# A change to a kernel

A Trainium2 kernel in Tile for eight cores. Each change is traced through the code before it is run; then its result is given, and at the end why.

## The inputs

From the reference program:

~~~python
kernel_name = 'mk_flamingo_gated_d1_seqx_r4_173103'
~~~

The reference program's inputs, by name, type and shape, before any split over the cores:

~~~text
x: bfloat16 [32, 112, 256]
ctx_1024: bfloat16 [32, 375, 256]
g_xattn: bfloat16 [1]
g_ffn: bfloat16 [1]
L0_xattn_Wq: bfloat16 [64, 256]
L0_xattn_bq: bfloat16 [64]
L0_xattn_Wk: bfloat16 [64, 256]
L0_xattn_bk: bfloat16 [64]
L0_xattn_Wv: bfloat16 [256, 256]
L0_xattn_bv: bfloat16 [256]
L0_ffn_Wr: bfloat16 [256, 8]
L0_ffn_norm_w: bfloat16 [8, 256]
L0_ffn_Wg: bfloat16 [8, 256, 512]
L0_ffn_Wu: bfloat16 [8, 256, 512]
L0_ffn_Wd: bfloat16 [8, 512, 256]
L0_ffn_f_norm: bfloat16 [256]
L0_ffn_fWg: bfloat16 [256, 128]
L0_ffn_fWu: bfloat16 [256, 128]
L0_ffn_fWd: bfloat16 [128, 256]
~~~

## The kernel

This version passes the check below.

~~~python
from concourse import mybir, masks
import concourse.bass as bass
ACT = mybir.ActivationFunctionType
OP = mybir.AluOpType
AX = mybir.AxisListType
F32 = mybir.dt.float32
BF = mybir.dt.bfloat16
NB, S, D, SK, E, F = 4, 112, 256, 375, 8, 512
T = NB * S
KJ, KP = 3, 125
CAP = 1024.0
GROUPS = [list(range(8))]
def input_shard_spec():
    ax = ("core_a", "core_b", "hbm")
    return {"x": (ax, None, None), "ctx_1024": (ax, None, None)}
def kernel(tc, ins, outs):
    nc = tc.nc
    out = outs[0]
    pid = nc.vector.partition_id()
    v, a, g, t, sy = nc.vector, nc.scalar, nc.gpsimd, nc.tensor, nc.sync
    with tc.sbuf_pool(name="c", bufs=1) as cp, tc.sbuf_pool(name="w", bufs=2) as wp, tc.psum_pool(
        name="ps", bufs=1
    ) as pp:
        def psA(shape, dt=F32):
            return pp.tile(shape, dt, tag="A", bufs=3, name="psA")
        def psB(shape, dt=F32):
            return pp.tile(shape, dt, tag="B", bufs=3, name="psB")
        xs = cp.tile([S, NB, D], BF, name="xs")
        sy.dma_start(out=xs[:], in_=ins["x"][:].rearrange("b s d -> s b d"))
        wqk = cp.tile([64, 2, D], BF, name="wqk")
        a.dma_start(out=wqk[:, 0, :], in_=ins["L0_xattn_Wq"][:, :])
        a.dma_start(out=wqk[:, 1, :], in_=ins["L0_xattn_Wk"][:, :])
        ctx = cp.tile([KP, NB, KJ, D], BF, name="ctx")
        for b in range(NB):
            sy.dma_start(out=ctx[:, b], in_=ins["ctx_1024"][b].rearrange("(p j) d -> p j d", j=KJ))
        wv = cp.tile([128, 2, D], BF, name="wv")
        a.dma_start(out=wv[:], in_=ins["L0_xattn_Wv"][:].rearrange("(k p) d -> p k d", p=128))
        bqk = cp.tile([64, 2], BF, name="bqk")
        a.dma_start(out=bqk[:, 0:1], in_=ins["L0_xattn_bq"][:].unsqueeze(1))
        a.dma_start(out=bqk[:, 1:2], in_=ins["L0_xattn_bk"][:].unsqueeze(1))
        bvb = cp.tile([KP, D], BF, name="bvb")
        a.dma_start(out=bvb[:], in_=ins["L0_xattn_bv"][:].partition_broadcast(KP))
        gg = cp.tile([128, 2], BF, name="gg")
        a.dma_start(out=gg[:, 0:1], in_=ins["g_xattn"][:].partition_broadcast(128))
        a.dma_start(out=gg[:, 1:2], in_=ins["g_ffn"][:].partition_broadcast(128))
        wr = cp.tile([128, 2, E], BF, name="wr")
        a.dma_start(out=wr[:], in_=ins["L0_ffn_Wr"][:].rearrange("(k p) e -> p k e", p=128))
        nw9 = cp.tile([9, D], BF, name="nw9")
        a.dma_start(out=nw9[0:8, :], in_=ins["L0_ffn_norm_w"][:, :])
        a.dma_start(out=nw9[8:9, :], in_=ins["L0_ffn_f_norm"][:].unsqueeze(0))
        fg = cp.tile([128, 2, 128], BF, name="fg")
        fu = cp.tile([128, 2, 128], BF, name="fu")
        fd = cp.tile([128, D], BF, name="fd")
        sy.dma_start(out=fg[:], in_=ins["L0_ffn_fWg"][:].rearrange("(k p) f -> p k f", p=128))
        sy.dma_start(out=fu[:], in_=ins["L0_ffn_fWu"][:].rearrange("(k p) f -> p k f", p=128))
        sy.dma_start(out=fd[:], in_=ins["L0_ffn_fWd"][:, :])
        wg = cp.tile([128, E, 2, F], BF, name="wg")
        wu = cp.tile([128, E, 2, F], BF, name="wu")
        wd = cp.tile([128, E, 4, D], BF, name="wd")
        for e in range(E):
            sy.dma_start(out=wg[:, e], in_=ins["L0_ffn_Wg"][e].rearrange("(k p) f -> p k f", p=128))
            sy.dma_start(out=wu[:, e], in_=ins["L0_ffn_Wu"][e].rearrange("(k p) f -> p k f", p=128))
            sy.dma_start(out=wd[:, e], in_=ins["L0_ffn_Wd"][e].rearrange("(k p) f -> p k f", p=128))
        ident = cp.tile([128, 128], BF, name="ident")
        masks.make_identity(nc, ident[:])
        lt = cp.tile([S, S], BF, name="lt")
        g.memset(lt[:], 1.0)
        g.affine_select(out=lt[:], in_=lt[:], pattern=[[1, S]], compare_op=OP.is_gt, fill=0.0, base=0, channel_multiplier=-1)
        ones = cp.tile([S, 128], BF, name="ones")
        v.memset(ones[:], 1.0)
        sel = cp.tile([E, E, 128], BF, name="sel")
        g.memset(sel[:], 1.0)
        g.affine_select(out=sel[:], in_=sel[:], pattern=[[-1, E], [0, 128]], compare_op=OP.is_equal, fill=0.0, base=0, channel_multiplier=1)
        rlt = cp.tile([S, 8, 8], F32, name="rlt")
        g.memset(rlt[:], 1.0)
        g.affine_select(out=rlt[:], in_=rlt[:], pattern=[[1, 8], [-1, 8]], compare_op=OP.is_gt, fill=0.0, base=0, channel_multiplier=0)
        pw = cp.tile([S, 3], F32, name="pw")
        g.memset(pw[:, 0:2], -0.5)
        g.memset(pw[:, 2:3], 0.5)
        tg = cp.tile([128, 2], F32, name="tg")
        a.activation(tg[:], gg[:], ACT.Tanh)
        bqf = cp.tile([64, 2], F32, name="bqf")
        v.tensor_copy(bqf[:], bqk[:])
        wqkT = cp.tile([128, 2, 2, 64], BF, name="wqkT")
        pt = psA([128, 2, 2, 64], BF)
        for i in range(2):
            for k in range(2):
                t.transpose(pt[:, i, k, :], wqk[:, i, k * 128 : (k + 1) * 128], ident[:64, :64])
        v.tensor_copy(wqkT[:], pt[:])
        wvT = cp.tile([128, 2, D], BF, name="wvT")
        pt = psA([128, 2, D], BF)
        for k in range(2):
            for o in range(2):
                t.transpose(pt[:, k, o * 128 : (o + 1) * 128], wv[:, o, k * 128 : (k + 1) * 128], ident[:])
        v.tensor_copy(wvT[:], pt[:])
        nwT = cp.tile([128, 2, 9], F32, name="nwT")
        pt = psA([128, 2, 10], BF)
        for k in range(2):
            t.transpose(pt[:, k, 0:9], nw9[:, k * 128 : (k + 1) * 128], ident[:9, :9])
        v.tensor_copy(nwT[:], pt[:, :, 0:9])
        st = cp.tile([S, NB, 6], F32, name="st")
        mv = cp.tile([S, NB, 2], F32, name="mv")
        rs = cp.tile([S, NB], F32, name="rs")
        xn = cp.tile([S, NB, D], BF, name="xn")
        for b in range(NB):
            v.bn_stats(st[:, b], xs[:, b])
        for b in range(NB):
            v.bn_aggr(mv[:, b], st[:, b])
        g.tensor_scalar(rs[:], mv[:, :, 1], 1e-5, None, OP.add)
        g.tensor_tensor(rs[:], rs[:], pw[:, 0:1].to_broadcast([S, NB]), OP.pow)
        for b in range(NB):
            v.tensor_scalar(xn[:, b], xs[:, b], mv[:, b, 0:1], rs[:, b : b + 1], OP.subtract, OP.mult)
        xnT = cp.tile([128, 2, T], BF, name="xnT")
        pt = psB([128, 2, T], BF)
        for b in range(NB):
            for k in range(2):
                t.transpose(pt[:, k, b * S : (b + 1) * S], xn[:, b, k * 128 : (k + 1) * 128], ident[:S, :S])
        v.tensor_copy(xnT[:], pt[:])
        pq = psA([64, T])
        for k in range(2):
            t.matmul(pq[:], lhsT=wqkT[:, 0, k, :], rhs=xnT[:, k, :], start=k == 0, stop=k == 1)
        qT = cp.tile([64, T], BF, name="qT")
        v.tensor_scalar(qT[:], pq[:], bqf[:, 0:1], None, OP.add)
        ctxT = cp.tile([128, NB, 2, SK], BF, name="ctxT")
        kT = cp.tile([64, NB, SK], BF, name="kT")
        sg = cp.tile([KP, NB, KJ, S], BF, name="sg")
        uT = cp.tile([128, NB, 2, S], BF, name="uT")
        x1 = cp.tile([S, NB, D], F32, name="x1")
        st2 = cp.tile([S, NB, 6], F32, name="st2")
        mv2 = cp.tile([S, NB, 2], F32, name="mv2")
        sc = cp.tile([S, NB, 3], F32, name="sc")
        h = cp.tile([S, NB, D], BF, name="h")
        hT = cp.tile([128, 2, T], BF, name="hT")
        L = cp.tile([S, NB, E], F32, name="L")
        ir = cp.tile([S, NB], F32, name="ir")
        for b in range(NB):
            pt = psB([128, 2, KJ, 126], BF)
            for k in range(2):
                for j in range(KJ):
                    t.transpose(pt[:, k, j, 0:KP], ctx[:, b, j, k * 128 : (k + 1) * 128], ident[:KP, :KP])
            (a.copy if b % 2 else v.tensor_copy)(ctxT[:, b].rearrange("p k (j c) -> p k j c", j=KJ), pt[:, :, :, 0:KP])
        for b in range(NB):
            pk = psA([64, SK])
            for k in range(2):
                t.matmul(pk[:], lhsT=wqkT[:, 1, k, :], rhs=ctxT[:, b, k, :], start=k == 0, stop=k == 1)
            a.activation(kT[:, b, :], pk[:], ACT.Identity, bias=bqf[:, 1:2])
        for b in range(NB):
            pz = psB([KP, KJ, S])
            for j in range(KJ):
                t.matmul(pz[:, j, :], lhsT=kT[:, b, j * KP : (j + 1) * KP], rhs=qT[:, b * S : (b + 1) * S], start=True, stop=True, skip_group_check=True)
            a.activation(sg[:, b], pz[:], ACT.Sigmoid, scale=0.125)
            pu = psA([128, 2, S])
            for k in range(2):
                for j in range(KJ):
                    t.matmul(pu[:, k, :], lhsT=ctx[:, b, j, k * 128 : (k + 1) * 128], rhs=sg[:, b, j, :], start=(k == 0 and j == 0), stop=j == KJ - 1, skip_group_check=True)
            v.tensor_copy(uT[:, b], pu[:])
            pa = psA([S, D])
            for j in range(KJ):
                t.matmul(pa[:], lhsT=sg[:, b, j, :], rhs=bvb[:], start=j == 0, stop=False)
            for k in range(2):
                t.matmul(pa[:], lhsT=uT[:, b, k, :], rhs=wvT[:, k, :], start=False, stop=k == 1)
            v.scalar_tensor_tensor(x1[:, b], pa[:], tg[:S, 0:1], xs[:, b], OP.mult, OP.add)
            v.bn_stats(st2[:, b], x1[:, b])
            v.bn_aggr(mv2[:, b], st2[:, b])
            v.tensor_scalar(sc[:, b, 0:1], mv2[:, b, 1:2], 1e-5, None, OP.add)
            v.tensor_scalar(sc[:, b, 1:2], mv2[:, b, 1:2], 1.0 + 1e-6, 1e-11, OP.mult, OP.add)
            v.tensor_scalar(sc[:, b, 2:3], mv2[:, b, 1:2], 1.0 + 1e-6, 1e-11, OP.mult, OP.add)
            g.tensor_tensor(sc[:, b], sc[:, b], pw[:], OP.pow)
            v.tensor_scalar(h[:, b], x1[:, b], mv2[:, b, 0:1], sc[:, b, 1:2], OP.subtract, OP.mult)
            v.tensor_tensor(ir[:, b : b + 1], sc[:, b, 0:1], sc[:, b, 2:3], OP.mult)
            pt = psB([128, 2, S], BF)
            for k in range(2):
                t.transpose(pt[:, k, :], h[:, b, k * 128 : (k + 1) * 128], ident[:S, :S])
            v.tensor_copy(hT[:, :, b * S : (b + 1) * S], pt[:])
            pl = psA([S, E])
            for k in range(2):
                t.matmul(pl[:], lhsT=hT[:, k, b * S : (b + 1) * S], rhs=wr[:, k, :], start=k == 0, stop=k == 1)
            v.tensor_scalar(L[:, b], pl[:], ir[:, b : b + 1], None, OP.mult)
        m8 = cp.tile([S, NB, 8], F32, name="m8")
        for b in range(NB):
            v.max(m8[:, b], L[:, b])
        mask = cp.tile([S, NB, E], BF, name="mask")
        v.tensor_tensor(mask[:], L[:], m8[:, :, 1:2].to_broadcast([S, NB, E]), OP.is_ge)
        dl = cp.tile([S, NB, E], F32, name="dl")
        v.tensor_tensor(dl[:], L[:], m8[:, :, 0:1].to_broadcast([S, NB, E]), OP.subtract)
        s1 = cp.tile([S, NB, E], F32, name="s1")
        s2 = cp.tile([S, NB, E], F32, name="s2")
        a.activation(s1[:], dl[:], ACT.Sigmoid)
        a.activation(s2[:], dl[:], ACT.Sigmoid, scale=-1.0)
        v.reciprocal(s2[:], s2[:])
        v.tensor_tensor(s1[:], s1[:], s2[:], OP.mult)
        sm = cp.tile([S, NB], F32, name="sm")
        v.tensor_reduce(sm[:], s1[:], AX.X, OP.add)
        v.reciprocal(sm[:], sm[:])
        v.tensor_tensor(s1[:], s1[:], mask[:], OP.mult)
        wt = cp.tile([S, NB, E], BF, name="wt")
        v.tensor_tensor(wt[:], s1[:], sm[:].unsqueeze(2).to_broadcast([S, NB, E]), OP.mult)
        ws = cp.tile([S, NB], F32, name="ws")
        v.tensor_reduce(ws[:], wt[:], AX.X, OP.add)
        pw8 = psA([E, T], BF)
        for b in range(NB):
            t.transpose(pw8[:, b * S : (b + 1) * S], wt[:, b, :], ident[:S, :S])
        wT = cp.tile([E, T], BF, name="wT")
        v.tensor_copy(wT[:], pw8[:])
        pcn = psB([S, NB, E])
        t.matmul(pcn[:].rearrange("p b e -> p (b e)"), lhsT=lt[:], rhs=mask[:].rearrange("p b e -> p (b e)"), start=True, stop=False, skip_group_check=True)
        for b in range(1, NB):
            for b2 in range(b):
                t.matmul(pcn[:, b, :], lhsT=ones[:, :S], rhs=mask[:, b2, :], start=False, stop=b == NB - 1 and b2 == b - 1, skip_group_check=True)
        loc = cp.tile([S, NB, E], F32, name="loc")
        v.tensor_copy(loc[:], pcn[:])
        ptt = psB([128, E])
        for b in range(NB):
            t.matmul(ptt[:], lhsT=ones[:], rhs=mask[:, b, :], start=b == 0, stop=b == NB - 1)
        mine = cp.tile([128, E], F32, name="mine")
        v.tensor_copy(mine[:], ptt[:])
        every = cp.tile([128, 8, E], F32, name="every")
        with tc.collective(replica_groups=GROUPS, shared_outs=[every[:]], sems=1, stream="cnt") as cc:
            inc = cc.remote_dma_broadcast_einops(every[:], mine[:], remote_sem=cc.sems[0], repeat="R p f -> S p R f")
            cc.wait_inc(cc.sems[0], inc, acquire=[every[:]])
        rl = cp.tile([S, 8], F32, name="rl")
        v.tensor_copy(rl[:].unsqueeze(1), rlt[:, bass.ds(pid, 1), :])
        bs = cp.tile([S, E, 8], F32, name="bs")
        v.tensor_tensor(bs[:], every[:S].rearrange("p r e -> p e r"), rl[:].unsqueeze(1).to_broadcast([S, E, 8]), OP.mult)
        base = cp.tile([S, E], F32, name="base")
        v.tensor_reduce(base[:], bs[:], AX.X, OP.add)
        v.tensor_tensor(loc[:], loc[:], base[:].unsqueeze(1).to_broadcast([S, NB, E]), OP.add)
        v.tensor_scalar(loc[:], loc[:], CAP, None, OP.is_ge)
        v.tensor_tensor(loc[:], loc[:], mask[:], OP.mult)
        ov = cp.tile([S, NB], F32, name="ov")
        v.tensor_reduce(ov[:], loc[:], AX.X, OP.max)
        ko = cp.tile([S, NB], F32, name="ko")
        kg = cp.tile([S, NB], F32, name="kg")
        v.tensor_scalar(ko[:], ov[:], tg[:S, 1:2], None, OP.mult)
        v.tensor_scalar(kg[:], ko[:], tg[:S, 1:2], -1.0, OP.subtract, OP.mult)
        cA = cp.tile([S, NB], F32, name="cA")
        cB = cp.tile([S, NB], F32, name="cB")
        v.tensor_tensor(cA[:], kg[:], ws[:], OP.mult)
        v.tensor_scalar(cA[:], cA[:], tg[:S, 1:2], None, OP.add)
        v.tensor_tensor(cA[:], cA[:], sc[:, :, 0], OP.mult)
        v.scalar_tensor_tensor(cB[:], cA[:], -1.0, mv2[:, :, 0], OP.mult, OP.mult)
        v.tensor_scalar(cA[:], cA[:], 1.0, None, OP.add)
        hf = cp.tile([128, 2, T], BF, name="hf")
        for k in range(2):
            v.tensor_scalar(hf[:, k, :], hT[:, k, :], nwT[:, k, 8:9], None, OP.mult)
        pg = psA([128, T])
        pu = psB([128, T])
        for k in range(2):
            t.matmul(pg[:], lhsT=fg[:, k, :], rhs=hf[:, k, :], start=k == 0, stop=k == 1)
        for k in range(2):
            t.matmul(pu[:], lhsT=fu[:, k, :], rhs=hf[:, k, :], start=k == 0, stop=k == 1)
        gf = cp.tile([128, T], BF, name="gf")
        a.activation(gf[:], pg[:], ACT.Gelu)
        af = cp.tile([128, T], BF, name="af")
        v.tensor_tensor(af[:], gf[:], pu[:], OP.mult)
        pre = cp.tile([S, NB, D], F32, name="pre")
        for b in range(NB):
            v.tensor_scalar(pre[:, b], x1[:, b], cA[:, b : b + 1], cB[:, b : b + 1], OP.mult, OP.add)
            pf = psA([S, D])
            t.matmul(pf[:], lhsT=af[:, b * S : (b + 1) * S], rhs=fd[:], start=True, stop=True)
            v.scalar_tensor_tensor(pre[:, b], pf[:], ko[:, b : b + 1], pre[:, b], OP.mult, OP.add)
        y = pp.tile([S, NB, D], F32, name="y")
        for e in range(E):
            pwb = psA([128, T])
            t.matmul(pwb[:], lhsT=sel[:, e, :], rhs=wT[:], start=True, stop=True)
            wb = wp.tile([128, T], BF, name="wb")
            a.copy(wb[:], pwb[:])
            hg = wp.tile([128, 2, T], BF, name="hg")
            hu = wp.tile([128, 2, T], BF, name="hu")
            for k in range(2):
                v.tensor_scalar(hg[:, k, :], hT[:, k, :], nwT[:, k, e : e + 1], None, OP.mult)
            v.tensor_tensor(hu[:], hg[:], wb[:].unsqueeze(1).to_broadcast([128, 2, T]), OP.mult)
            for f in range(4):
                pg = psA([128, T])
                pu = psB([128, T])
                for k in range(2):
                    t.matmul(pg[:], lhsT=wg[:, e, k, f * 128 : (f + 1) * 128], rhs=hg[:, k, :], start=k == 0, stop=k == 1)
                for k in range(2):
                    t.matmul(pu[:], lhsT=wu[:, e, k, f * 128 : (f + 1) * 128], rhs=hu[:, k, :], start=k == 0, stop=k == 1)
                gt = wp.tile([128, T], BF, name="gt", bufs=4)
                a.activation(gt[:], pg[:], ACT.Gelu)
                at = wp.tile([128, T], BF, name="at", bufs=4)
                v.tensor_tensor(at[:], gt[:], pu[:], OP.mult)
                for b in range(NB):
                    t.matmul(y[:, b, :], lhsT=at[:, b * S : (b + 1) * S], rhs=wd[:, e, f, :], start=(e == 0 and f == 0 and b % 2 == 0), stop=(e == E - 1 and f == 3), skip_group_check=True)
        ot = cp.tile([128, NB, D], BF, name="ot")
        g.memset(ot[96:128], 0.0)
        for b in range(NB):
            v.scalar_tensor_tensor(ot[:S, b], y[:, b, :], kg[:, b : b + 1], pre[:, b], OP.mult, OP.add)
        all_o = cp.tile([128, 8, NB * D], BF, name="all_o")
        with tc.collective(replica_groups=GROUPS, shared_outs=[all_o[:]], sems=1, stream="out") as cc:
            inc = cc.remote_dma_broadcast_einops(all_o[:], ot[:].rearrange("p b d -> p (b d)"), remote_sem=cc.sems[0], repeat="R p f -> S p R f")
            cc.wait_inc(cc.sems[0], inc, acquire=[all_o[:]])
        for r in range(8):
            (sy if r % 2 else a).dma_start(out=out[r * NB : (r + 1) * NB].rearrange("b s d -> s b d"), in_=all_o[:S, r].rearrange("p (b d) -> p b d", b=NB))
~~~

## The check

Each version is built for the chip and then run in the instruction-level simulator with its race detector on. The run must end, and the outputs must be finite and agree with the reference within bounds. A version can fail by a data race, a semaphore race, a deadlock, NaN or inf, wrong values, a read of memory that it has not written, or a refusal by the build. The simulator fills memory that was never written with NaN and refuses most reads of bytes that still belong to an earlier tile. Tile gives a tile its slot at its first write; tiles of one tag take their slots in the order in which the code first writes them, while other ready work may be reordered; a deadlock over slots is found when the kernel is built. The race detector takes semaphore waits and drains, with what follows from them, as order. Queue order serves between TensorE's matmuls and transposes, except in the row-tile case below; on another engine it does not order a compute instruction's write after an earlier compute instruction's read, whatever the distance. It also counts as data races, when nothing orders them, two engines on one PSUM bank and 32-partition quadrant, reads included; two matmuls from different row tiles of one tiling mode into one bank and quadrant; and two Pool instructions in which different Q7 cores both read or both write the same 16 partitions, the cores being counted from each operand's start partition. A wait on an engine's compute instruction covers its earlier compute instructions. Most reads of SBUF or PSUM bytes last written under another tensor's name are refused, padding included.

## Change 1, to the kernel above

~~~diff
--- before.py
+++ after.py
@@ -1,10 +1,13 @@
-from concourse import mybir, masks
+from concourse import mybir
 import concourse.bass as bass
+import ml_dtypes
+import numpy as np
 ACT = mybir.ActivationFunctionType
 OP = mybir.AluOpType
 AX = mybir.AxisListType
 F32 = mybir.dt.float32
 BF = mybir.dt.bfloat16
+I32 = mybir.dt.int32
 NB, S, D, SK, E, F = 4, 112, 256, 375, 8, 512
 T = NB * S
 KJ, KP = 3, 125
@@ -13,11 +16,26 @@
 def input_shard_spec():
     ax = ("core_a", "core_b", "hbm")
     return {"x": (ax, None, None), "ctx_1024": (ax, None, None)}
+def _consts():
+    b = np.zeros((128, 128 + 112 + 128), np.float32)
+    b[:, :128] = np.eye(128)
+    b[:112, 128:240] = np.triu(np.ones((112, 112)), 1)
+    b[:, 240:368] = 1.0
+    f = np.zeros((128, 3 + 3 + 3 + 32 + 64), np.float32)
+    f[:, 0:3] = (-0.5, -0.5, 0.5)
+    f[:, 3:6] = (1.0, 1.0 + 1e-6, 1.0 + 1e-6)
+    f[:, 6:9] = (1e-5, 1e-11, 1e-11)
+    f[:, 9:41] = np.tile(2.0 ** np.arange(8), 4)
+    f[:, 41:105] = (np.arange(8)[None, :] < np.arange(8)[:, None]).astype(np.float32).reshape(-1)
+    return b.astype(ml_dtypes.bfloat16), f
 def kernel(tc, ins, outs):
     nc = tc.nc
     out = outs[0]
     pid = nc.vector.partition_id()
     v, a, g, t, sy = nc.vector, nc.scalar, nc.gpsimd, nc.tensor, nc.sync
+    cb_np, cf_np = _consts()
+    cb_d = nc.inline_tensor(cb_np, name="cbf")
+    cf_d = nc.inline_tensor(cf_np, name="cfp")
     with tc.sbuf_pool(name="c", bufs=1) as cp, tc.sbuf_pool(name="w", bufs=2) as wp, tc.psum_pool(
         name="ps", bufs=1
     ) as pp:
@@ -27,66 +45,105 @@
             return pp.tile(shape, dt, tag="B", bufs=3, name="psB")
         xs = cp.tile([S, NB, D], BF, name="xs")
         sy.dma_start(out=xs[:], in_=ins["x"][:].rearrange("b s d -> s b d"))
+        cb = cp.tile([128, cb_np.shape[1]], BF, name="cb")
+        a.dma_start(out=cb[:], in_=cb_d[:, :])
+        ctx = cp.tile([KP, NB, KJ, D], BF, name="ctx")
         wqk = cp.tile([64, 2, D], BF, name="wqk")
+        cf = cp.tile([128, cf_np.shape[1]], F32, name="cf")
+        bqk = cp.tile([64, 2], BF, name="bqk")
+        wv = cp.tile([128, 2, D], BF, name="wv")
+        bvb = cp.tile([KP, D], BF, name="bvb")
+        gg = cp.tile([128, 2], BF, name="gg")
+        sy.dma_start(out=ctx[:, 0], in_=ins["ctx_1024"][0].rearrange("(p j) d -> p j d", j=KJ))
         a.dma_start(out=wqk[:, 0, :], in_=ins["L0_xattn_Wq"][:, :])
-        a.dma_start(out=wqk[:, 1, :], in_=ins["L0_xattn_Wk"][:, :])
-        ctx = cp.tile([KP, NB, KJ, D], BF, name="ctx")
-        for b in range(NB):
-            sy.dma_start(out=ctx[:, b], in_=ins["ctx_1024"][b].rearrange("(p j) d -> p j d", j=KJ))
-        wv = cp.tile([128, 2, D], BF, name="wv")
-        a.dma_start(out=wv[:], in_=ins["L0_xattn_Wv"][:].rearrange("(k p) d -> p k d", p=128))
-        bqk = cp.tile([64, 2], BF, name="bqk")
+        sy.dma_start(out=wqk[:, 1, :], in_=ins["L0_xattn_Wk"][:, :])
+        a.dma_start(out=cf[:], in_=cf_d[:, :])
+        sy.dma_start(out=ctx[:, 1], in_=ins["ctx_1024"][1].rearrange("(p j) d -> p j d", j=KJ))
         a.dma_start(out=bqk[:, 0:1], in_=ins["L0_xattn_bq"][:].unsqueeze(1))
+        sy.dma_start(out=ctx[:, 2], in_=ins["ctx_1024"][2].rearrange("(p j) d -> p j d", j=KJ))
         a.dma_start(out=bqk[:, 1:2], in_=ins["L0_xattn_bk"][:].unsqueeze(1))
-        bvb = cp.tile([KP, D], BF, name="bvb")
+        sy.dma_start(out=ctx[:, 3], in_=ins["ctx_1024"][3].rearrange("(p j) d -> p j d", j=KJ))
+        a.dma_start(out=gg[:, 0:1], in_=ins["g_xattn"][:].partition_broadcast(128))
+        sy.dma_start(out=wv[:], in_=ins["L0_xattn_Wv"][:].rearrange("(k p) d -> p k d", p=128))
+        a.dma_start(out=gg[:, 1:2], in_=ins["g_ffn"][:].partition_broadcast(128))
         a.dma_start(out=bvb[:], in_=ins["L0_xattn_bv"][:].partition_broadcast(KP))
-        gg = cp.tile([128, 2], BF, name="gg")
-        a.dma_start(out=gg[:, 0:1], in_=ins["g_xattn"][:].partition_broadcast(128))
-        a.dma_start(out=gg[:, 1:2], in_=ins["g_ffn"][:].partition_broadcast(128))
         wr = cp.tile([128, 2, E], BF, name="wr")
-        a.dma_start(out=wr[:], in_=ins["L0_ffn_Wr"][:].rearrange("(k p) e -> p k e", p=128))
         nw9 = cp.tile([9, D], BF, name="nw9")
-        a.dma_start(out=nw9[0:8, :], in_=ins["L0_ffn_norm_w"][:, :])
-        a.dma_start(out=nw9[8:9, :], in_=ins["L0_ffn_f_norm"][:].unsqueeze(0))
         fg = cp.tile([128, 2, 128], BF, name="fg")
         fu = cp.tile([128, 2, 128], BF, name="fu")
         fd = cp.tile([128, D], BF, name="fd")
-        sy.dma_start(out=fg[:], in_=ins["L0_ffn_fWg"][:].rearrange("(k p) f -> p k f", p=128))
-        sy.dma_start(out=fu[:], in_=ins["L0_ffn_fWu"][:].rearrange("(k p) f -> p k f", p=128))
-        sy.dma_start(out=fd[:], in_=ins["L0_ffn_fWd"][:, :])
-        wg = cp.tile([128, E, 2, F], BF, name="wg")
-        wu = cp.tile([128, E, 2, F], BF, name="wu")
+        g.dma_start(out=nw9[0:8, :], in_=ins["L0_ffn_norm_w"][:, :])
+        g.dma_start(out=nw9[8:9, :], in_=ins["L0_ffn_f_norm"][:].unsqueeze(0))
+        g.dma_start(out=wr[:], in_=ins["L0_ffn_Wr"][:].rearrange("(k p) e -> p k e", p=128))
+        wgu = cp.tile([128, E, 2, 2, F], BF, name="wgu")
         wd = cp.tile([128, E, 4, D], BF, name="wd")
         for e in range(E):
-            sy.dma_start(out=wg[:, e], in_=ins["L0_ffn_Wg"][e].rearrange("(k p) f -> p k f", p=128))
-            sy.dma_start(out=wu[:, e], in_=ins["L0_ffn_Wu"][e].rearrange("(k p) f -> p k f", p=128))
+            sy.dma_start(out=wgu[:, e, :, 0, :], in_=ins["L0_ffn_Wg"][e].rearrange("(k p) f -> p k f", p=128))
+            sy.dma_start(out=wgu[:, e, :, 1, :], in_=ins["L0_ffn_Wu"][e].rearrange("(k p) f -> p k f", p=128))
             sy.dma_start(out=wd[:, e], in_=ins["L0_ffn_Wd"][e].rearrange("(k p) f -> p k f", p=128))
-        ident = cp.tile([128, 128], BF, name="ident")
-        masks.make_identity(nc, ident[:])
-        lt = cp.tile([S, S], BF, name="lt")
-        g.memset(lt[:], 1.0)
-        g.affine_select(out=lt[:], in_=lt[:], pattern=[[1, S]], compare_op=OP.is_gt, fill=0.0, base=0, channel_multiplier=-1)
-        ones = cp.tile([S, 128], BF, name="ones")
-        v.memset(ones[:], 1.0)
-        sel = cp.tile([E, E, 128], BF, name="sel")
-        g.memset(sel[:], 1.0)
-        g.affine_select(out=sel[:], in_=sel[:], pattern=[[-1, E], [0, 128]], compare_op=OP.is_equal, fill=0.0, base=0, channel_multiplier=1)
-        rlt = cp.tile([S, 8, 8], F32, name="rlt")
-        g.memset(rlt[:], 1.0)
-        g.affine_select(out=rlt[:], in_=rlt[:], pattern=[[1, 8], [-1, 8]], compare_op=OP.is_gt, fill=0.0, base=0, channel_multiplier=0)
-        pw = cp.tile([S, 3], F32, name="pw")
-        g.memset(pw[:, 0:2], -0.5)
-        g.memset(pw[:, 2:3], 0.5)
-        tg = cp.tile([128, 2], F32, name="tg")
-        a.activation(tg[:], gg[:], ACT.Tanh)
-        bqf = cp.tile([64, 2], F32, name="bqf")
-        v.tensor_copy(bqf[:], bqk[:])
+            if e == 0:
+                sy.dma_start(out=fg[:], in_=ins["L0_ffn_fWg"][:].rearrange("(k p) f -> p k f", p=128))
+                sy.dma_start(out=fu[:], in_=ins["L0_ffn_fWu"][:].rearrange("(k p) f -> p k f", p=128))
+                sy.dma_start(out=fd[:], in_=ins["L0_ffn_fWd"][:, :])
+        ident = cb[:, 0:128]
+        lt = cb[:S, 128:240]
+        ones = cb[:S, 240:368]
+        pw = cf[:S, 0:3]
+        mulc = cf[:S, 3:6]
+        addc = cf[:S, 6:9]
+        pow2 = cf[:1, 9:41].rearrange("p (b e) -> p b e", b=NB)
+        rlt = cf[:S, 41:105].rearrange("p (a b) -> p a b", a=8)
         wqkT = cp.tile([128, 2, 2, 64], BF, name="wqkT")
         pt = psA([128, 2, 2, 64], BF)
         for i in range(2):
             for k in range(2):
                 t.transpose(pt[:, i, k, :], wqk[:, i, k * 128 : (k + 1) * 128], ident[:64, :64])
         v.tensor_copy(wqkT[:], pt[:])
+        st = cp.tile([S, NB, 6], F32, name="st")
+        mv = cp.tile([S, NB, 2], F32, name="mv")
+        rs = cp.tile([S, NB], F32, name="rs")
+        xn = cp.tile([S, NB, D], BF, name="xn")
+        for b in range(NB):
+            v.bn_stats(st[:, b], xs[:, b])
+        for b in range(NB):
+            v.bn_aggr(mv[:, b], st[:, b])
+        v.tensor_scalar(rs[:], mv[:, :, 1], 1e-5, None, OP.add)
+        g.tensor_tensor(rs[:], rs[:], pw[:, 0:1].to_broadcast([S, NB]), OP.pow)
+        for b in range(NB):
+            v.tensor_scalar(xn[:, b], xs[:, b], mv[:, b, 0:1], rs[:, b : b + 1], OP.subtract, OP.mult)
+        ctxT = cp.tile([128, NB, 2, SK], BF, name="ctxT")
+        kT = cp.tile([64, NB, SK], BF, name="kT")
+        def ctx_t(b):
+            pt = psB([128, 2, KJ, 126], BF)
+            for k in range(2):
+                for j in range(KJ):
+                    t.transpose(pt[:, k, j, 0:KP], ctx[:, b, j, k * 128 : (k + 1) * 128], ident[:KP, :KP])
+            (v.tensor_copy if b % 2 else a.copy)(ctxT[:, b].rearrange("p k (j c) -> p k j c", j=KJ), pt[:, :, :, 0:KP])
+        bqf = cp.tile([64, 2], F32, name="bqf")
+        v.tensor_copy(bqf[:], bqk[:])
+        tg = cp.tile([128, 2], F32, name="tg")
+        a.activation(tg[:], gg[:], ACT.Tanh)
+        def kproj(b):
+            pk = psA([64, SK])
+            for k in range(2):
+                t.matmul(pk[:], lhsT=wqkT[:, 1, k, :], rhs=ctxT[:, b, k, :], start=k == 0, stop=k == 1)
+            a.activation(kT[:, b, :], pk[:], ACT.Identity, bias=bqf[:, 1:2])
+        ctx_t(0)
+        kproj(0)
+        xnT = cp.tile([128, 2, T], BF, name="xnT")
+        pt = psB([128, 2, T], BF)
+        for b in range(NB):
+            for k in range(2):
+                t.transpose(pt[:, k, b * S : (b + 1) * S], xn[:, b, k * 128 : (k + 1) * 128], ident[:S, :S])
+        v.tensor_copy(xnT[:], pt[:])
+        pq = psA([64, T])
+        for k in range(2):
+            t.matmul(pq[:], lhsT=wqkT[:, 0, k, :], rhs=xnT[:, k, :], start=k == 0, stop=k == 1)
+        qT = cp.tile([64, T], BF, name="qT")
+        v.tensor_scalar(qT[:], pq[:], bqf[:, 0:1], None, OP.add)
+        for b in range(1, NB):
+            ctx_t(b)
+            kproj(b)
         wvT = cp.tile([128, 2, D], BF, name="wvT")
         pt = psA([128, 2, D], BF)
         for k in range(2):
@@ -98,31 +155,6 @@
         for k in range(2):
             t.transpose(pt[:, k, 0:9], nw9[:, k * 128 : (k + 1) * 128], ident[:9, :9])
         v.tensor_copy(nwT[:], pt[:, :, 0:9])
-        st = cp.tile([S, NB, 6], F32, name="st")
-        mv = cp.tile([S, NB, 2], F32, name="mv")
-        rs = cp.tile([S, NB], F32, name="rs")
-        xn = cp.tile([S, NB, D], BF, name="xn")
-        for b in range(NB):
-            v.bn_stats(st[:, b], xs[:, b])
-        for b in range(NB):
-            v.bn_aggr(mv[:, b], st[:, b])
-        g.tensor_scalar(rs[:], mv[:, :, 1], 1e-5, None, OP.add)
-        g.tensor_tensor(rs[:], rs[:], pw[:, 0:1].to_broadcast([S, NB]), OP.pow)
-        for b in range(NB):
-            v.tensor_scalar(xn[:, b], xs[:, b], mv[:, b, 0:1], rs[:, b : b + 1], OP.subtract, OP.mult)
-        xnT = cp.tile([128, 2, T], BF, name="xnT")
-        pt = psB([128, 2, T], BF)
-        for b in range(NB):
-            for k in range(2):
-                t.transpose(pt[:, k, b * S : (b + 1) * S], xn[:, b, k * 128 : (k + 1) * 128], ident[:S, :S])
-        v.tensor_copy(xnT[:], pt[:])
-        pq = psA([64, T])
-        for k in range(2):
-            t.matmul(pq[:], lhsT=wqkT[:, 0, k, :], rhs=xnT[:, k, :], start=k == 0, stop=k == 1)
-        qT = cp.tile([64, T], BF, name="qT")
-        v.tensor_scalar(qT[:], pq[:], bqf[:, 0:1], None, OP.add)
-        ctxT = cp.tile([128, NB, 2, SK], BF, name="ctxT")
-        kT = cp.tile([64, NB, SK], BF, name="kT")
         sg = cp.tile([KP, NB, KJ, S], BF, name="sg")
         uT = cp.tile([128, NB, 2, S], BF, name="uT")
         x1 = cp.tile([S, NB, D], F32, name="x1")
@@ -130,31 +162,23 @@
         mv2 = cp.tile([S, NB, 2], F32, name="mv2")
         sc = cp.tile([S, NB, 3], F32, name="sc")
         h = cp.tile([S, NB, D], BF, name="h")
-        hT = cp.tile([128, 2, T], BF, name="hT")
+        hT = cp.tile([128, 2, NB, S], BF, name="hT")
         L = cp.tile([S, NB, E], F32, name="L")
         ir = cp.tile([S, NB], F32, name="ir")
-        for b in range(NB):
-            pt = psB([128, 2, KJ, 126], BF)
-            for k in range(2):
-                for j in range(KJ):
-                    t.transpose(pt[:, k, j, 0:KP], ctx[:, b, j, k * 128 : (k + 1) * 128], ident[:KP, :KP])
-            (a.copy if b % 2 else v.tensor_copy)(ctxT[:, b].rearrange("p k (j c) -> p k j c", j=KJ), pt[:, :, :, 0:KP])
-        for b in range(NB):
-            pk = psA([64, SK])
-            for k in range(2):
-                t.matmul(pk[:], lhsT=wqkT[:, 1, k, :], rhs=ctxT[:, b, k, :], start=k == 0, stop=k == 1)
-            a.activation(kT[:, b, :], pk[:], ACT.Identity, bias=bqf[:, 1:2])
+        m8 = cp.tile([S, NB, 8], F32, name="m8")
         for b in range(NB):
             pz = psB([KP, KJ, S])
             for j in range(KJ):
                 t.matmul(pz[:, j, :], lhsT=kT[:, b, j * KP : (j + 1) * KP], rhs=qT[:, b * S : (b + 1) * S], start=True, stop=True, skip_group_check=True)
             a.activation(sg[:, b], pz[:], ACT.Sigmoid, scale=0.125)
+        for b in range(NB):
             pu = psA([128, 2, S])
             for k in range(2):
                 for j in range(KJ):
                     t.matmul(pu[:, k, :], lhsT=ctx[:, b, j, k * 128 : (k + 1) * 128], rhs=sg[:, b, j, :], start=(k == 0 and j == 0), stop=j == KJ - 1, skip_group_check=True)
-            v.tensor_copy(uT[:, b], pu[:])
-            pa = psA([S, D])
+            a.copy(uT[:, b], pu[:])
+        for b in range(NB):
+            pa = psB([S, D])
             for j in range(KJ):
                 t.matmul(pa[:], lhsT=sg[:, b, j, :], rhs=bvb[:], start=j == 0, stop=False)
             for k in range(2):
@@ -162,27 +186,32 @@
             v.scalar_tensor_tensor(x1[:, b], pa[:], tg[:S, 0:1], xs[:, b], OP.mult, OP.add)
             v.bn_stats(st2[:, b], x1[:, b])
             v.bn_aggr(mv2[:, b], st2[:, b])
-            v.tensor_scalar(sc[:, b, 0:1], mv2[:, b, 1:2], 1e-5, None, OP.add)
-            v.tensor_scalar(sc[:, b, 1:2], mv2[:, b, 1:2], 1.0 + 1e-6, 1e-11, OP.mult, OP.add)
-            v.tensor_scalar(sc[:, b, 2:3], mv2[:, b, 1:2], 1.0 + 1e-6, 1e-11, OP.mult, OP.add)
-            g.tensor_tensor(sc[:, b], sc[:, b], pw[:], OP.pow)
+            v.scalar_tensor_tensor(sc[:, b], mulc, mv2[:, b, 1:2], addc, OP.mult, OP.add)
+            g.tensor_tensor(sc[:, b], sc[:, b], pw, OP.pow)
+        for b in range(NB):
             v.tensor_scalar(h[:, b], x1[:, b], mv2[:, b, 0:1], sc[:, b, 1:2], OP.subtract, OP.mult)
             v.tensor_tensor(ir[:, b : b + 1], sc[:, b, 0:1], sc[:, b, 2:3], OP.mult)
-            pt = psB([128, 2, S], BF)
+            pt = psA([128, 2, S], BF)
             for k in range(2):
                 t.transpose(pt[:, k, :], h[:, b, k * 128 : (k + 1) * 128], ident[:S, :S])
-            v.tensor_copy(hT[:, :, b * S : (b + 1) * S], pt[:])
-            pl = psA([S, E])
-            for k in range(2):
-                t.matmul(pl[:], lhsT=hT[:, k, b * S : (b + 1) * S], rhs=wr[:, k, :], start=k == 0, stop=k == 1)
+            a.copy(hT[:, :, b, :], pt[:])
+            pl = psB([S, E])
+            for k in range(2):
+                t.matmul(pl[:], lhsT=hT[:, k, b, :], rhs=wr[:, k, :], start=k == 0, stop=k == 1)
             v.tensor_scalar(L[:, b], pl[:], ir[:, b : b + 1], None, OP.mult)
-        m8 = cp.tile([S, NB, 8], F32, name="m8")
-        for b in range(NB):
             v.max(m8[:, b], L[:, b])
         mask = cp.tile([S, NB, E], BF, name="mask")
         v.tensor_tensor(mask[:], L[:], m8[:, :, 1:2].to_broadcast([S, NB, E]), OP.is_ge)
         dl = cp.tile([S, NB, E], F32, name="dl")
         v.tensor_tensor(dl[:], L[:], m8[:, :, 0:1].to_broadcast([S, NB, E]), OP.subtract)
+        pc = psA([1, NB, E])
+        t.matmul(pc[:].rearrange("p b e -> p (b e)"), lhsT=ones[:, :1], rhs=mask[:].rearrange("p b e -> p (b e)"), start=True, stop=True)
+        fl = cp.tile([1, NB, E], F32, name="fl")
+        v.scalar_tensor_tensor(fl[:], pc[:], 0.5, pow2, OP.is_ge, OP.mult)
+        bm = cp.tile([1, NB], F32, name="bm")
+        v.tensor_reduce(bm[:], fl[:], AX.X, OP.add)
+        par = cp.tile([1, NB], I32, name="par")
+        v.tensor_copy(par[:], bm[:])
         s1 = cp.tile([S, NB, E], F32, name="s1")
         s2 = cp.tile([S, NB, E], F32, name="s2")
         a.activation(s1[:], dl[:], ACT.Sigmoid)
@@ -197,13 +226,8 @@
         v.tensor_tensor(wt[:], s1[:], sm[:].unsqueeze(2).to_broadcast([S, NB, E]), OP.mult)
         ws = cp.tile([S, NB], F32, name="ws")
         v.tensor_reduce(ws[:], wt[:], AX.X, OP.add)
-        pw8 = psA([E, T], BF)
-        for b in range(NB):
-            t.transpose(pw8[:, b * S : (b + 1) * S], wt[:, b, :], ident[:S, :S])
-        wT = cp.tile([E, T], BF, name="wT")
-        v.tensor_copy(wT[:], pw8[:])
         pcn = psB([S, NB, E])
-        t.matmul(pcn[:].rearrange("p b e -> p (b e)"), lhsT=lt[:], rhs=mask[:].rearrange("p b e -> p (b e)"), start=True, stop=False, skip_group_check=True)
+        t.matmul(pcn[:].rearrange("p b e -> p (b e)"), lhsT=lt, rhs=mask[:].rearrange("p b e -> p (b e)"), start=True, stop=False, skip_group_check=True)
         for b in range(1, NB):
             for b2 in range(b):
                 t.matmul(pcn[:, b, :], lhsT=ones[:, :S], rhs=mask[:, b2, :], start=False, stop=b == NB - 1 and b2 == b - 1, skip_group_check=True)
@@ -211,85 +235,133 @@
         v.tensor_copy(loc[:], pcn[:])
         ptt = psB([128, E])
         for b in range(NB):
-            t.matmul(ptt[:], lhsT=ones[:], rhs=mask[:, b, :], start=b == 0, stop=b == NB - 1)
+            t.matmul(ptt[:], lhsT=ones, rhs=mask[:, b, :], start=b == 0, stop=b == NB - 1)
         mine = cp.tile([128, E], F32, name="mine")
         v.tensor_copy(mine[:], ptt[:])
         every = cp.tile([128, 8, E], F32, name="every")
         with tc.collective(replica_groups=GROUPS, shared_outs=[every[:]], sems=1, stream="cnt") as cc:
             inc = cc.remote_dma_broadcast_einops(every[:], mine[:], remote_sem=cc.sems[0], repeat="R p f -> S p R f")
             cc.wait_inc(cc.sems[0], inc, acquire=[every[:]])
-        rl = cp.tile([S, 8], F32, name="rl")
-        v.tensor_copy(rl[:].unsqueeze(1), rlt[:, bass.ds(pid, 1), :])
-        bs = cp.tile([S, E, 8], F32, name="bs")
-        v.tensor_tensor(bs[:], every[:S].rearrange("p r e -> p e r"), rl[:].unsqueeze(1).to_broadcast([S, E, 8]), OP.mult)
-        base = cp.tile([S, E], F32, name="base")
-        v.tensor_reduce(base[:], bs[:], AX.X, OP.add)
-        v.tensor_tensor(loc[:], loc[:], base[:].unsqueeze(1).to_broadcast([S, NB, E]), OP.add)
-        v.tensor_scalar(loc[:], loc[:], CAP, None, OP.is_ge)
-        v.tensor_tensor(loc[:], loc[:], mask[:], OP.mult)
-        ov = cp.tile([S, NB], F32, name="ov")
-        v.tensor_reduce(ov[:], loc[:], AX.X, OP.max)
+        def finish(b):
+            if b == 0:
+                coefficients()
+            v.tensor_scalar(pre[:, b], x1[:, b], cA[:, b : b + 1], cB[:, b : b + 1], OP.mult, OP.add)
+            v.scalar_tensor_tensor(pre[:, b], fb[:, b], ko[:, b : b + 1], pre[:, b], OP.mult, OP.add)
+            v.scalar_tensor_tensor(ot[:S, b], acc[b][:], kg[:, b : b + 1], pre[:, b], OP.mult, OP.add)
+            with tc.collective(replica_groups=GROUPS, shared_outs=[all_o[b][:]], sems=1, stream=f"out{b}") as cc:
+                inc = cc.remote_dma_broadcast_einops(all_o[b][:], ot[:, b], remote_sem=cc.sems[0], repeat="R p f -> S p R f")
+                cc.wait_inc(cc.sems[0], inc, acquire=[all_o[b][:]])
+            (a if b % 2 else sy).dma_start(out=out[:, :, :].rearrange("(r b) s d -> b s r d", b=NB)[b], in_=all_o[b][:S])
+        pre = cp.tile([S, NB, D], F32, name="pre")
+        ot = cp.tile([128, NB, D], BF, name="ot")
+        g.memset(ot[96:128], 0.0)
+        all_o = [cp.tile([128, 8, D], BF, name=f"all_o{b}") for b in range(NB)]
         ko = cp.tile([S, NB], F32, name="ko")
         kg = cp.tile([S, NB], F32, name="kg")
-        v.tensor_scalar(ko[:], ov[:], tg[:S, 1:2], None, OP.mult)
-        v.tensor_scalar(kg[:], ko[:], tg[:S, 1:2], -1.0, OP.subtract, OP.mult)
         cA = cp.tile([S, NB], F32, name="cA")
         cB = cp.tile([S, NB], F32, name="cB")
-        v.tensor_tensor(cA[:], kg[:], ws[:], OP.mult)
-        v.tensor_scalar(cA[:], cA[:], tg[:S, 1:2], None, OP.add)
-        v.tensor_tensor(cA[:], cA[:], sc[:, :, 0], OP.mult)
-        v.scalar_tensor_tensor(cB[:], cA[:], -1.0, mv2[:, :, 0], OP.mult, OP.mult)
-        v.tensor_scalar(cA[:], cA[:], 1.0, None, OP.add)
-        hf = cp.tile([128, 2, T], BF, name="hf")
-        for k in range(2):
-            v.tensor_scalar(hf[:, k, :], hT[:, k, :], nwT[:, k, 8:9], None, OP.mult)
+        def coefficients():
+            rl = cp.tile([S, 8], F32, name="rl")
+            v.tensor_copy(rl[:].unsqueeze(1), rlt[:, bass.ds(pid, 1), :])
+            bs = cp.tile([S, E, 8], F32, name="bs")
+            v.tensor_tensor(bs[:], every[:S].rearrange("p r e -> p e r"), rl[:].unsqueeze(1).to_broadcast([S, E, 8]), OP.mult)
+            base = cp.tile([S, E], F32, name="base")
+            v.tensor_reduce(base[:], bs[:], AX.X, OP.add)
+            v.tensor_tensor(loc[:], loc[:], base[:].unsqueeze(1).to_broadcast([S, NB, E]), OP.add)
+            v.tensor_scalar(loc[:], loc[:], CAP, None, OP.is_ge)
+            v.tensor_tensor(loc[:], loc[:], mask[:], OP.mult)
+            ov = cp.tile([S, NB], F32, name="ov")
+            v.tensor_reduce(ov[:], loc[:], AX.X, OP.max)
+            v.tensor_scalar(ko[:], ov[:], tg[:S, 1:2], None, OP.mult)
+            v.tensor_scalar(kg[:], ko[:], tg[:S, 1:2], -1.0, OP.subtract, OP.mult)
+            v.tensor_tensor(cA[:], kg[:], ws[:], OP.mult)
+            v.tensor_scalar(cA[:], cA[:], tg[:S, 1:2], None, OP.add)
+            v.tensor_tensor(cA[:], cA[:], sc[:, :, 0], OP.mult)
+            v.scalar_tensor_tensor(cB[:], cA[:], -1.0, mv2[:, :, 0], OP.mult, OP.mult)
+            v.tensor_scalar(cA[:], cA[:], 1.0, None, OP.add)
+        hf = cp.tile([128, 2, NB, S], BF, name="hf")
+        for k in range(2):
+            v.tensor_scalar(hf[:, k], hT[:, k], nwT[:, k, 8:9], None, OP.mult)
         pg = psA([128, T])
         pu = psB([128, T])
         for k in range(2):
-            t.matmul(pg[:], lhsT=fg[:, k, :], rhs=hf[:, k, :], start=k == 0, stop=k == 1)
-        for k in range(2):
-            t.matmul(pu[:], lhsT=fu[:, k, :], rhs=hf[:, k, :], start=k == 0, stop=k == 1)
+            t.matmul(pg[:], lhsT=fg[:, k, :], rhs=hf[:, k].rearrange("p b s -> p (b s)"), start=k == 0, stop=k == 1)
+        for k in range(2):
+            t.matmul(pu[:], lhsT=fu[:, k, :], rhs=hf[:, k].rearrange("p b s -> p (b s)"), start=k == 0, stop=k == 1)
         gf = cp.tile([128, T], BF, name="gf")
         a.activation(gf[:], pg[:], ACT.Gelu)
-        af = cp.tile([128, T], BF, name="af")
-        v.tensor_tensor(af[:], gf[:], pu[:], OP.mult)
-        pre = cp.tile([S, NB, D], F32, name="pre")
-        for b in range(NB):
-            v.tensor_scalar(pre[:, b], x1[:, b], cA[:, b : b + 1], cB[:, b : b + 1], OP.mult, OP.add)
+        af = cp.tile([128, NB, S], BF, name="af")
+        v.tensor_tensor(af[:].rearrange("p b s -> p (b s)"), gf[:], pu[:], OP.mult)
+        fb = cp.tile([S, NB, D], BF, name="fb")
+        for b in range(NB):
             pf = psA([S, D])
-            t.matmul(pf[:], lhsT=af[:, b * S : (b + 1) * S], rhs=fd[:], start=True, stop=True)
-            v.scalar_tensor_tensor(pre[:, b], pf[:], ko[:, b : b + 1], pre[:, b], OP.mult, OP.add)
-        y = pp.tile([S, NB, D], F32, name="y")
+            t.matmul(pf[:], lhsT=af[:, b, :], rhs=fd[:], start=True, stop=True)
+            a.copy(fb[:, b], pf[:])
         for e in range(E):
-            pwb = psA([128, T])
-            t.matmul(pwb[:], lhsT=sel[:, e, :], rhs=wT[:], start=True, stop=True)
-            wb = wp.tile([128, T], BF, name="wb")
-            a.copy(wb[:], pwb[:])
-            hg = wp.tile([128, 2, T], BF, name="hg")
-            hu = wp.tile([128, 2, T], BF, name="hu")
-            for k in range(2):
-                v.tensor_scalar(hg[:, k, :], hT[:, k, :], nwT[:, k, e : e + 1], None, OP.mult)
-            v.tensor_tensor(hu[:], hg[:], wb[:].unsqueeze(1).to_broadcast([128, 2, T]), OP.mult)
+            for k in range(2):
+                g.tensor_scalar(wgu[:, e, k], wgu[:, e, k], nwT[:, k, e : e + 1], None, OP.mult)
+        acc = [cp.tile([S, D], F32, name=f"acc{b}") for b in range(NB)]
+        for b in range(NB):
+            g.memset(acc[b][:], 0.0)
+        PG = [psA([128, 4, S]) for _ in range(3)]
+        PU = [psB([128, 4, S]) for _ in range(3)]
+        Y = [pp.tile([S, D], F32, name=f"y{i}") for i in range(2)]
+        GT = [cp.tile([128, 4, S], BF, name=f"gt{i}") for i in range(3)]
+        AT = [cp.tile([128, 4, S], BF, name=f"at{i}") for i in range(3)]
+        NI = NB * E
+        step = [tc.alloc_semaphore(f"step{i}") for i in range(NI)]
+        s_end = [tc.alloc_semaphore(f"s_end{i}") for i in range(NB)]
+        words = {}
+        def word(eng, b):
+            words[eng, b] = r = eng.alloc_register(f"word{b}")
+            eng.reg_load(r, par[0:1, b : b + 1])
+        bits = {eng: eng.alloc_register("bit") for eng in (t, a, v)}
+        def active(eng, i):
+            eng.reg_alu(bits[eng], words[eng, i // E], 1 << (i % E), OP.bitwise_and)
+            return eng.If_ne(bits[eng], 0)
+        def gate_up(i):
+            b, e = divmod(i, E)
+            for dst, gu in ((PG[i % 3], 0), (PU[i % 3], 1)):
+                for f in range(4):
+                    for k in range(2):
+                        mm = t.matmul(dst[:, f, :], lhsT=wgu[:, e, k, gu, f * 128 : (f + 1) * 128], rhs=hT[:, k, b, :], start=k == 0, stop=k == 1, skip_group_check=True)
+            mm.then_inc(step[i], 1)
+        def down(i):
+            e = i % E
+            t.wait_ge(step[i], 3)
             for f in range(4):
-                pg = psA([128, T])
-                pu = psB([128, T])
-                for k in range(2):
-                    t.matmul(pg[:], lhsT=wg[:, e, k, f * 128 : (f + 1) * 128], rhs=hg[:, k, :], start=k == 0, stop=k == 1)
-                for k in range(2):
-                    t.matmul(pu[:], lhsT=wu[:, e, k, f * 128 : (f + 1) * 128], rhs=hu[:, k, :], start=k == 0, stop=k == 1)
-                gt = wp.tile([128, T], BF, name="gt", bufs=4)
-                a.activation(gt[:], pg[:], ACT.Gelu)
-                at = wp.tile([128, T], BF, name="at", bufs=4)
-                v.tensor_tensor(at[:], gt[:], pu[:], OP.mult)
-                for b in range(NB):
-                    t.matmul(y[:, b, :], lhsT=at[:, b * S : (b + 1) * S], rhs=wd[:, e, f, :], start=(e == 0 and f == 0 and b % 2 == 0), stop=(e == E - 1 and f == 3), skip_group_check=True)
-        ot = cp.tile([128, NB, D], BF, name="ot")
-        g.memset(ot[96:128], 0.0)
-        for b in range(NB):
-            v.scalar_tensor_tensor(ot[:S, b], y[:, b, :], kg[:, b : b + 1], pre[:, b], OP.mult, OP.add)
-        all_o = cp.tile([128, 8, NB * D], BF, name="all_o")
-        with tc.collective(replica_groups=GROUPS, shared_outs=[all_o[:]], sems=1, stream="out") as cc:
-            inc = cc.remote_dma_broadcast_einops(all_o[:], ot[:].rearrange("p b d -> p (b d)"), remote_sem=cc.sems[0], repeat="R p f -> S p R f")
-            cc.wait_inc(cc.sems[0], inc, acquire=[all_o[:]])
-        for r in range(8):
-            (sy if r % 2 else a).dma_start(out=out[r * NB : (r + 1) * NB].rearrange("b s d -> s b d"), in_=all_o[:S, r].rearrange("p (b d) -> p b d", b=NB))
+                mm = t.matmul(Y[i % 2][:], lhsT=AT[i % 3][:, f, :], rhs=wd[:, e, f, :], start=f == 0, stop=f == 3)
+            mm.then_inc(step[i], 1)
+        def gelu(i):
+            a.wait_ge(step[i], 1)
+            a.activation(GT[i % 3][:], PG[i % 3][:], ACT.Gelu).then_inc(step[i], 1)
+        def mult(i):
+            v.wait_ge(step[i], 2)
+            v.tensor_tensor(AT[i % 3][:], GT[i % 3][:], PU[i % 3][:], OP.mult).then_inc(step[i], 1)
+        def accum(i):
+            b, e = divmod(i, E)
+            v.wait_ge(step[i], 4)
+            v.scalar_tensor_tensor(acc[b][:], Y[i % 2][:], wt[:, b, e : e + 1], acc[b][:], OP.mult, OP.add)
+        def section(b, lo, hi, done):
+            with tc.tile_critical(name=f"ffn{b}", done=done):
+                for eng, first, second in ((t, down, gate_up), (a, None, gelu), (v, accum, mult)):
+                    for i in range(lo, hi):
+                        if i % E == 0 and i < NI:
+                            word(eng, i // E)
+                        if first and 0 <= i - 3 < NI:
+                            with active(eng, i - 3):
+                                first(i - 3)
+                            eng.end_ifs()
+                        if i < NI:
+                            with active(eng, i):
+                                second(i)
+                            eng.end_ifs()
+                v.drain().then_inc(s_end[b], 1)
+        ends = [0, 11, 19, 27, 35]
+        held = [hT, wd, wgu, wt] + PG + PU + Y + GT + AT
+        for b in range(NB):
+            lo, hi = ends[b], ends[b + 1]
+            used = held + [acc[q] for q in range(NB) if max(lo - 3, q * E) < min(hi - 3, (q + 1) * E)]
+            used += [par] if any(i % E == 0 for i in range(lo, min(hi, NI))) else []
+            section(b, lo, hi, {(s_end[b], 1): [x_[:] for x_ in used]})
+            finish(b)
~~~

### Trace

1. Hunks in order.
   - Constants move to `_consts`, loaded into `cb` and `cf`; `ident`, `lt`, `ones`, `pw`, `rlt` become slices of them.
   - Loads are reordered and some move to the `g` queue; `wg` and `wu` merge into `wgu`.
   - `ctx_t` and `kproj` interleave with the xn chain; the attention loop is split, with tags A and B swapped for `pa`, `pt` and `pl`.
   - `sc` is formed from `mulc` and `addc`; `hT` and `hf` become 4-D.
   - `pc`, `fl`, `bm`, `par` build one active-expert word per batch.
   - `finish(b)` and `coefficients()` replace the tail; the output goes out per batch in four collectives.
   - `wgu` is scaled in place on `g`; `acc` is zeroed.
   - The expert loop becomes four `tile_critical` sections with `step[0..31]`, `s_end[0..3]`, `PG`, `PU`, `GT`, `AT` at depth 3 and `Y` at depth 2.

2. Constants. `b` has 368 columns, cut at 128, 240 and 368; `f` has 3+3+3+32+64 = 105, cut at 3, 6, 9, 41 and 105. `triu(...,1)` gives 1 where column > row, as the old `lt` did. Row r of `rlt` is 1 where the column is below r, the old `is_gt` on `pid`. All bytes are written by the DMAs into `cb` and `cf` before use. Closed.

3. Statistics. Is `sc` the same? It is `mulc*var + addc` with columns (1, 1e-5) and (1+1e-6, 1e-11) twice, then `pow` by (-0.5, -0.5, 0.5), on SBUF operands legal for Pool. Same values as before.

4. Word. `pc` is a count per (b, e) on partition 0; `>= 0.5` times 2^e sums to at most 255, exact in F32, and is copied to I32. Only `pc` is in PSUM in that instruction. Skipping an expert with no token leaves out a zero term, since `wt` is zero there. Closed.

5. Expert algebra. Scaling `wgu` rows by `nwT[:, k, e]` equals scaling `hT`. The weight `wt` moves from the up input to after the down product; both are linear in it. `wgu[:, e, k]` covers gate and up, as the old `hg` fed both. The values agree.

6. PSUM banks. `PG[i]` is 4*112*4 = 1792 bytes, one bank; three in tag A, three in B, two `Y`, eight banks in all. In `gate_up` each f has its own group, with k inner, so a later `start` clears bits only after the previous group has finished. Closed.

7. Section bounds: `ends` = 0, 11, 19, 27, 35. Section 0 issues gate_up 0..10 and down/accum 0..7; section 1 gate_up 11..18 and down/accum 8..15; section 3 gate_up 27..31 and down/accum 24..31. `acc[0]` belongs to section 0 only, and `finish(0)` follows its drain through `done`. Words are loaded at i = 0, 8, 16, 24, ahead of use.

8. Semaphore counts. An active step sees +1 from gate_up's last matmul, +1 from gelu, +1 from mult, +1 from down's last matmul; the waits are 1, 2, 3, 4 in that order. Each `step[i]` is used once. All three engines test the same bit, so an inactive step neither waits nor counts. No cycle: down(i) follows gate_up(i+2), which waits for nothing. Closed.

9. Does gate_up(i) overwrite `PG[i%3]` while it is read? For i = 3, PE first runs down(0), which waits `step[0] >= 3`; that is mult(0), which itself followed gelu(0). Both readers are finished. `GT[0]`: gelu(3) waits for gate_up(3), after the same wait. `AT[0]`: mult(3) waits for gelu(3), hence gate_up(3)'s last matmul, which completes after down(0), as the Trainium skill's page "TensorE: Matmul & The Clock Gate" states that matmuls complete in program order. Closed for all three.

10. Is `Y[i%2]` free when down(i) writes it? Its earlier reader is accum(i-2), on VectorE. Taking i = 2 with steps 0 to 5 active, the VectorE order from `(v, accum, mult)` is mult(0), mult(1), mult(2), accum(0), mult(3), accum(1), mult(4), accum(2), mult(5). The PE order is gate_up(0), gate_up(1), gate_up(2), down(0), gate_up(3), down(1), gate_up(4), down(2).
   - down(2) writes `Y[0]`, which accum(0) reads.
   - down(2)'s only wait is `t.wait_ge(step[2], 3)`, met by mult(2).
   - mult(2) stands before accum(0) on VectorE, so it says nothing about accum(0).
   - Earlier PE waits are mult(0) and mult(1), earlier still. gate_up has no wait, and ScalarE never waits on accum.
   - accum has no `then_inc` at all, so before the section's closing drain PE could learn of it only through a later mult: mult(3) would cover accum(0), but that is waited for by down(3).
   So the write of down(2) and the read of accum(0) are unordered.

11. Middle and last trips. i = 14: down(14) waits for mult(14), which comes after accum(11); accum(12), the reader of `Y[0]`, comes after mult(14). i = 31: down(31) waits for mult(31), which follows accum(28); accum(29) reads `Y[1]` after that. The gap repeats throughout. In time gate_up(4)'s 16 matmuls may well hide it, but queue spacing across engines is not order. Inside `tile_critical` the printed waits are the ones that exist here.

12. Are both steps active in practice? Each batch has 112 tokens picking two of eight experts, and which steps are active depends on the routing; neighbouring active steps i-2 and i are likely. The same pair is also a same-bank, same-quadrant access by PE write and VectorE read, partitions 0 to 111, which the Trainium skill's page "PSUM — Partial Sum Buffer" makes a collision.

13. Another place: `acc[b]` is read and written by successive accums. At i = 33 and 34 accum(30) and accum(31) stand next to each other, no mult between; accum(31) waits `step[31] >= 4`, which is PE's down(31) and does not cover accum(30). The Trainium skill's page "VectorE: DVE Perf Modes" says a same-engine read after write is not safe without a wait or an intervening operation. A second unordered pair.

14. Space: the large new tiles are `wgu` at 32 KiB, replacing the same total, and 16 KiB in total for `all_o`, as before, now in four pieces; no pressure. The operands checked are legal.

15. Weighing. The routing, algebra, semaphore counts and depth-3 buffers hold. The depth-2 `Y` does not: down(i) can overwrite a bank that accum(i-2) is still to read, and no chain of waits orders them on any schedule. The `acc` chain is a further fault of the same kind. The forecast is a data race.

Verdict before the run: it fails with a data race (chance of passing: 8 in 100).

### Result

The version failed with a data race.

~~~text
concourse.bass_interp.WorkerRaceCondition: Worker process crashed during simulation: 2 (exit code 1), 3 (exit code 1), 4 (exit code 1), 5 (exit code 1), 6 (exit code 1), 7 (exit code 1)
Worker 2 raised bass_rust.PsumBankConflict: PSUM bank conflict (core 1): DVE READ(y0_540) and the earlier PE WRITE(y0_540) both use PSUM bank 6, partitions 0-31, and nothing orders them: the earlier instruction is PE instruction #346 and engine DVE is only synchronized with PE instructions through #344. Two engines may not access one 2048-byte PSUM bank within the same 32-partition quadrant at the same time, reads included and whether or not their bytes overlap (here partitions 0-111 on PE and 0-111 on DVE): the bank is one single-ported RAM per partition and the hardware does not arbitrate. O [cut]
Prior Instruction I-743 :  PE Matmult out=[dt.float32@y0_540_set:[[256, 112], [1, 256]]] in=[dt.bfloat16@wd_138_set+4352:[[8192, 128], [1, 256]], dt.bfloat16@at1_546_set+112:[[448, 128], [1, 112]]] start_tensor_calc=False stop_tensor_calc=False tile_size=(128, 128) tile_position=(0, 0)  layer=timed_kernel
Current Instruction I-996 : DVE TensorScalarPtr wait:S[step2]>=4 out=[dt.float32@acc0_526_set:[[256, 112], [1, 256]]] in=[dt.float32@y0_540_set:[[256, 112], [1, 256]], dt.bfloat16@wt_446_set+2:[[32, 112], [1, 1]], dt.float32@acc0_526_set:[[256, 112], [1, 256]]] op0=AluOpType.mult reverse0=False op1=AluOpType.add reverse1=False apply_transpose=False is_tensor_scalar_addr=False is_scalar_tensor_tensor=True is_tensor_tensor_scan=False negate_second_output=False  layer=timed_kernel
Prior Instruction Traceback:
File "kernel.py", line 366, in kernel
section(b, lo, hi, {(s_end[b], 1): 
~~~

## Trying a fix

Step 10 found it: `wd` offset 4352 is e=4, f=1, so PE I-743 is down(4) writing `y0`; DVE I-996, waiting `step2>=4`, is accum(2), synchronized through #344, short of #346. Here accum is made to signal PE, surviving skipped steps; VectorE needs that signal for step 13's `acc` chain.

~~~diff
--- before.py
+++ after.py
@@ -342,11 +342,15 @@
             b, e = divmod(i, E)
             v.wait_ge(step[i], 4)
-            v.scalar_tensor_tensor(acc[b][:], Y[i % 2][:], wt[:, b, e : e + 1], acc[b][:], OP.mult, OP.add)
+            v.scalar_tensor_tensor(acc[b][:], Y[i % 2][:], wt[:, b, e : e + 1], acc[b][:], OP.mult, OP.add).then_inc(step[i], 1)
         def section(b, lo, hi, done):
             with tc.tile_critical(name=f"ffn{b}", done=done):
-                for eng, first, second in ((t, down, gate_up), (a, None, gelu), (v, accum, mult)):
+                for eng, lag, first, second in ((t, 5, down, gate_up), (a, 0, None, gelu), (v, 4, accum, mult)):
                     for i in range(lo, hi):
                         if i % E == 0 and i < NI:
                             word(eng, i // E)
+                        if lag and 0 <= i - lag < NI:
+                            with active(eng, i - lag):
+                                eng.wait_ge(step[i - lag], 5)
+                            eng.end_ifs()
                         if first and 0 <= i - 3 < NI:
                             with active(eng, i - 3):
~~~

Every active accum raises its count to 5. PE waits for accum(j) before position down(j+2), even if that step is skipped; VectorE waits before accum(j+1). The fifth increment follows the wait for 4, and accum(j) never depends on down(j+2), so no semaphore race or cycle appears. The added branches and waits touch no tile. Remaining risk: a fault at a section boundary, in a collective or in the values that the first crash hid. Chance of passing: 77 in 100.

The patched version passed the check.

The run confirms that the `y0` pair is ordered; it was not run on a chip. The patch cures the fault and keeps the change's depths. The self-wait between accum(7) and accum(8), which use different `acc` tiles, adds nothing: section 0's `v.drain()` already stands between them. "VectorE needs that signal" is too strong: a `v.drain()` before each accum would also order the `acc` chain. No run tested the VectorE wait alone, so it is not proven.

## Why change 1 failed

The deciding rule, in the message and in the PSUM page that step 12 names: two engines must not use one bank and quadrant unordered. Before the change `y` was written and read outside any `tile_critical`, so Tile itself made the waits. Inside the section only written ones exist.

A run on hardware could go wrong too: by that page a PE write meeting a VectorE read raises an error, and the read mostly returns wrong data. How often the timing meets is not run.

The trace in hindsight. Step 10 decided it, with `down(2)` against accum(0); the message reports the same kind of pair two steps later, so the doubt in step 12 about both steps being active is settled for that pair.

Step 11, "The gap repeats throughout", goes too far. Sections 1 to 3 begin with downs 8 and 9, 16 and 17, 24 and 25. Their readers, such as accum(6) and accum(7), precede the previous section's `v.drain().then_inc(s_end[b], 1)`, and `done` lists `Y`, so those six pairs are likely ordered; not run separately. Step 15's "on any schedule" goes too far in the same way.

Step 11's 16 matmuls of spacing also assume that no step is skipped: an inactive step issues none.

Step 13's `acc` fault is not in the message, and the step names too few pairs. `down(i)` waits for mult(i), which covers only accums up to i-3, so an accum is not ordered after the one before it by any wait, whether or not a mult stands between. The patched version waits for each active accum's fifth count before the next accum, so lacks it.

To carry over. When a hand-synchronised loop rotates a PSUM buffer at depth n, check that some wait which the producer makes before it writes for step i covers, directly or through other engines, the consumer's read of step i - n; a reader that increments nothing can be covered by a later compute instruction or drain on its engine that does increment.
